# A change to a kernel

A Trainium2 kernel in raw Bass. Each change is traced through the code before it is run; then its result is given, and at the end why.

## The inputs

From the reference program:

~~~python
kernel_name = 'mk_xattn_ffn_d4_seqx_r8_1718f1'
~~~

The reference program's inputs, by name, type and shape:

~~~text
x: float32 [16, 128, 128]
ctx_1024: float32 [16, 128, 128]
L0_xattn_Wq: float32 [128, 128]
L0_xattn_Wkv: float32 [128, 256]
L0_xattn_Wproj: float32 [128, 128]
L0_xattn_q_gamma: float32 [8]
L0_xattn_k_gamma: float32 [8]
L0_ffn_weight: float32 [128, 128]
L0_ffn_ln_gamma: float32 [128]
L0_ffn_ln_beta: float32 [128]
L1_xattn_Wq: float32 [128, 8]
L1_xattn_bq: float32 [8]
L1_xattn_Wout: float32 [128, 128]
L1_xattn_bout: float32 [128]
L1_ffn_cn_w1: float32 [128, 128]
L1_ffn_cn_b1: float32 [128]
L1_ffn_cn_w2: float32 [128, 64]
L1_ffn_cn_b2: float32 [64]
L1_ffn_cn_w3: float32 [64, 32]
L1_ffn_cn_b3: float32 [32]
L1_ffn_cn_w4: float32 [32, 1]
L1_ffn_cn_b4: float32 [1]
L1_ffn_gc_w1: float32 [128, 64]
L1_ffn_gc_b1: float32 [64]
L1_ffn_gc_w2: float32 [64, 32]
L1_ffn_gc_b2: float32 [32]
L1_ffn_gc_w3: float32 [32, 1]
L1_ffn_gc_b3: float32 [1]
L1_ffn_adaptive_range: float32 [1]
L2_xattn_Wq: float32 [128, 128]
L2_xattn_bq: float32 [128]
L2_xattn_Wk: float32 [128, 128]
L2_xattn_bk: float32 [128]
L2_xattn_Wv: float32 [128, 128]
L2_xattn_bv: float32 [128]
L2_xattn_Wo: float32 [128, 128]
L2_xattn_bo: float32 [128]
L2_ffn_w1s: float32 [128, 512]
L2_ffn_w2s: float32 [128, 512]
L2_ffn_w3s: float32 [512, 128]
L2_ffn_W1: float32 [8, 128, 512]
L2_ffn_W2: float32 [8, 128, 512]
L2_ffn_W3: float32 [8, 512, 128]
L2_ffn_Wg: float32 [128, 8]
L3_xattn_Wq: float32 [128, 128]
L3_xattn_bq: float32 [128]
L3_xattn_Wk: float32 [128, 128]
L3_xattn_bk: float32 [128]
L3_xattn_Wv: float32 [128, 128]
L3_xattn_bv: float32 [128]
L3_xattn_Wo: float32 [128, 128]
L3_xattn_bo: float32 [128]
L3_ffn_w1: float32 [512, 128]
L3_ffn_b1: float32 [512]
L3_ffn_w2: float32 [128, 512]
L3_ffn_b2: float32 [128]
~~~

## The kernel

This version passes the check below. Parts that the changes do not touch are left out, as marked.

~~~python
from contextlib import ExitStack
import numpy as np
import concourse.bass as bass
from concourse import mybir
ALU = mybir.AluOpType
ACT = mybir.ActivationFunctionType
AX = mybir.AxisListType
F32 = mybir.dt.float32
BF16 = mybir.dt.bfloat16
I32 = mybir.dt.int32
U32 = mybir.dt.uint32
P = 128
B = 16
H, HD = 16, 8
CB = 4
# ... lines 16 to 33 left out
def past(n):
    return n + 1 + LEAD
# ... lines 36 to 56 left out
def make_constants():
# ... lines 58 to 84 left out
    c["first"] = np.broadcast_to(NE - np.arange(NE, dtype=np.float32), (P, NE))
    c["tile_rows"] = np.broadcast_to(P * np.arange(B, dtype=np.float32), (P, B))
    c["token"] = (P * np.arange(B)[None, :] + p[:, None]).astype(np.float32)
    c["no_token"] = (P * (B + np.arange(NX))[None, :] + p[:, None]).astype(np.float32)
    c["tile_no"] = np.broadcast_to(np.arange(NX, dtype=np.float32), (P, NX))
# ... lines 90 to 95 left out
ST_ATT = (0, 4, 6)
# ... lines 97 to 108 left out
def build_program(nc, I, out):
    with ExitStack() as ctx:
# ... lines 111 to 119 left out
        bank = [t[:, u, :] for t in (score_ps, *prob_ps, chain_ps) for u in range(2)]
# ... lines 121 to 128 left out
        identb = sb("identb", [P, P], BF16)
# ... lines 130 to 136 left out
        xn = sb("xn", [P, 2, CB, P])
# ... lines 138 to 263 left out
        s_xn, s_tr, s_xT = item("s_xn"), item("s_tr"), item("s_xT")
# ... lines 265 to 277 left out
        s_atp, s_atc, s_y, s_xup = item("s_atp"), item("s_atc"), item("s_y"), item("s_xup")
# ... lines 279 to 316 left out
        for l in (1, 2):
            wsrc += [I[f"{ATT[l]}_{w}"] for w in ("Wq", "Wk", "Wv", "Wo")]
        for i, s in enumerate(wsrc):
            (loads0 if i < 3 else loads).append((wraw[:, i, :], s))
        loads0 += [(gam[:, k, :], row(f"L0_xattn_{w}_gamma").broadcast_to([P, HD])) for k, w in enumerate("qk")]
        loads0.append(loads[0])
        del loads[0]
        for l in (1, 2):
            loads += [(colraw[:, 2 * l:2 * l + 1], col(f"{ATT[l]}_bq")),
                      (colraw[:, 2 * l + 1:2 * l + 2], col(f"{ATT[l]}_bk")),
                      (colraw[:, 5 + l:6 + l], col(f"{ATT[l]}_bv")),
                      (borow[:, l, :], row(f"{ATT[l]}_bo").broadcast_to([P, P]))]
        loads += [(w_c[:], I["L1_xattn_Wq"]), (bq_c[:], row("L1_xattn_bq").broadcast_to([P, HD]))]
        loads_mid = [(w_f0[:], I["L0_ffn_weight"]),
              (lncol[:, 0:1], col("L0_ffn_ln_gamma")), (lncol[:, 1:2], col("L0_ffn_ln_beta")),
              (wout_c[:], I["L1_xattn_Wout"]), (bout_c[:], row("L1_xattn_bout").broadcast_to([P, P]))]
        loads1 = [(CN[1], I["L1_ffn_cn_w1"]), (CN[2], I["L1_ffn_cn_w2"]), (CN[3][0:64, 0:32], I["L1_ffn_cn_w3"]),
# ... lines 334 to 339 left out
                  (b_l1[:, 3:4], row("L1_ffn_cn_b4").broadcast_to([P, 1])),
                  (b_l1[0:64, 4:5], col("L1_ffn_gc_b1")), (b_l1[0:32, 5:6], col("L1_ffn_gc_b2")),
                  (b_l1[:, 6:7], row("L1_ffn_gc_b3").broadcast_to([P, 1])),
                  (b_l1[:, 7:8], row("L1_ffn_adaptive_range").broadcast_to([P, 1]))]
# ... lines 344 to 353 left out
        loads7 = [(wb[:, 0, :].rearrange("p (k d) -> p k d", k=FK), w3rows(I["L3_ffn_w1"])), (wb[:, 1, :], I["L3_ffn_w2"]),
                  (b1row[:], row("L3_ffn_b1").broadcast_to([P, FF])), (b2row[:], row("L3_ffn_b2").broadcast_to([P, P]))]
# ... lines 356 to 367 left out
        def tjob(st, c):
            return 2 * c + 1 if st == 0 else NC * (1 + st) + c
# ... lines 370 to 408 left out
        def pe_rms_rows(pe, m):
            c, is_k = of_rms(m)
            xs = ctxT[:, c, :] if is_k else xT[:, c % 2, :]
            pe.wait_ge(s_xT, past(m))
# ... lines 413 to 436 left out
        def dve_normed(dve, ch, m):
# ... lines 438 to 441 left out
            dve.tensor_tensor(grouped(rn[:, m % 2, :]), grouped(normed_ps(m)[:]),
                              inv.rearrange("p (g l) -> p g l", g=8).unsqueeze(2).broadcast_to([P, 8, HD, 8]),
                              ALU.mult).then_inc(s_rms, 1)
        def pe_ctx_columns(pe, c):
            pe.wait_ge(s_ctx[c % 2], 16 * (c // 2 + 1))
            pe.wait_ge(s_xT, past(2 * c - 2))
# ... lines 448 to 450 left out
        def pe_x_columns(pe, c):
            pe.wait_ge(s_xn, past(c))
            pe.wait_ge(s_xT, past(2 * c - 1))
            for k in range(CB):
                mm = pe.transpose(bank[1][:, k * P:(k + 1) * P], xn[:, c % 2, k, :], ident)
            mm.then_inc(s_tr, 1)
        def act_prep_columns(act, t):
# ... lines 458 to 461 left out
            act.activation(ctxT[:, c, :] if t % 2 == 0 else xT[:, c % 2, :], bank[t % 2][:], ACT.Copy).then_inc(s_xT, 1)
# ... lines 463 to 521 left out
        def pe_maxT(pe, l, b):
# ... lines 523 to 526 left out
            for j in range(GH):
                mm = pe.transpose(o[:, j * P:(j + 1) * P], mpad[:, n % 2, j, :], identb[:])
# ... lines 529 to 546 left out
        def pe_values(pe, l, b, pair):
            n = B * l + b
            pe.wait_ge(s_exp, past(2 * n + pair))
            if pair == 0:
                pe.wait_ge(s_xup, past(upd(ST_ATT[l], max(b - 2, -1))))
# ... lines 552 to 586 left out
                              ALU.subtract).then_inc(s_mparts, 1)
        def max_parts(n, part):
            return mpad[:, n % 2].rearrange("p j (f r a w) -> p r w a f j", f=2, a=2, w=2)[:, 0, part]
        def heads_ps(n):
            return chain_of(n)[:, 2 * P:4 * P].rearrange("p (l w) -> p l w", w=OW)[:, :, 0:18].rearrange("p l (f w) -> p l f w", f=2)
        def dve_recip(dve, l, b):
            n = B * l + b
            dve.wait_ge(s_or, past(n))
            dve.reciprocal(rden[:].rearrange("p (l f) -> p l f", f=2), heads_ps(n)[:, :, :, HD]).then_inc(s_rden, 1)
        def dve_norm(dve, l, b):
            n = B * l + b
            dve.wait_ge(s_rden, past(n))
            dve.wait_ge(s_atp, past(n - 2))
            dve.tensor_tensor(att[:, n % 2, :].rearrange("p (l f d) -> p l f d", l=8, f=2), heads_ps(n)[:, :, :, 0:HD],
                              rden[:].rearrange("p (l f) -> p l f", f=2).unsqueeze(3).broadcast_to([P, 8, 2, HD]),
                              ALU.mult).then_inc(s_norm, 1)
        def dve_update(dve, l, b):
            n = B * l + b
            dve.wait_ge(s_y, past(n))
            if l > 0 and b == 0:
                dve.wait_ge(s_xb, l)
            dve.tensor_tensor(x_sb[:, b, :], x_sb[:, b, :], chain_of(n)[:, P:2 * P], ALU.add).then_inc(s_xup, 1)
        def dve_batch_stats(dve, ch, l, b):
            dve.wait_ge(s_xup, past(upd(ST_ATT[l], b)))
            ins = dve.bn_stats(stats_all[:, b, :], x_sb[:, b, :])
            if b % CB == CB - 1:
                ch.step(ins)
                dve_aggregate(dve, ch, range(b + 1 - CB, b + 1))
        def dve_aggregate(dve, ch, batches):
            for b in batches:
                ins = dve.bn_aggr(mv[:, b, :], stats_all[:, b, :])
            ch.step(ins)
            bs = slice(batches[0], batches[-1] + 1)
            dve.tensor_scalar(vareps[:, bs], mv[:, bs, 1], EPS, None, ALU.add).then_inc(s_var, len(batches))
        def dve_stats_of(dve, ch, batches):
            for b in batches:
                ins = dve.bn_stats(stats_all[:, b, :], x_sb[:, b, :])
            ch.step(ins)
            dve_aggregate(dve, ch, batches)
        def act_heads(act, l, b):
            n = B * l + b
            act.wait_ge(s_av, past(2 * n + 1))
            act.wait_ge(s_or, past(n - 2))
            act.activation(o_sb[:, n % 2, :], chain_of(n)[:, 0:2 * P], ACT.Copy).then_inc(s_oc, 1)
        def act_attT(act, l, b):
            n = B * l + b
            act.wait_ge(s_atp, past(n))
            act.wait_ge(s_y, past(n - 2))
            act.activation(attT[:, n % 2, :], chain_of(n)[:, 0:P], ACT.Copy).then_inc(s_atc, 1)
        def act_maxima(act, l, b):
            n = B * l + b
            act.wait_ge(s_mtp, past(n))
            act.wait_ge(s_st, past(2 * (2 * (n - 1) + 1) + 1))
            act.activation(maxrows[:], prob_ps[0][:, 0, 0:GH * P // 2].bitcast(BF16), ACT.Copy).then_inc(s_mt, 1)
        def act_exp(act, l, b, pair):
            n = B * l + b
            act.wait_ge(s_st, past(2 * (2 * n + pair) + 1))
            act.wait_ge(s_av, past(2 * (n - 1) + pair))
            act.activation(probs[:, pair, :], prob_ps[pair][:].rearrange("p f n -> p (f n)"), ACT.Exp,
# ... lines 646 to 652 stand in the diff
            columns(0)
            project(0)
            for c in range(1, NC):
                columns(c)
# ... lines 657 to 664 stand in the diff
            for c in range(NC):
                act_hi(act, qjob(l, c), bias)
                if c + 1 < NC:
                    act_columns(act, tjob(ST_ATT[l], c + 1), (c + 1) % 2)
                act_mid(act, qjob(l, c), bias)
                act_lo(act, qjob(l, c), bias)
        def queries_dve(dve, l, update):
            update(0)
            update(1)
            dve_rows(dve, ST_ATT[l], 0)
            dve_rows(dve, ST_ATT[l], 1)
            update(2)
            update(3)
            dve_rows(dve, ST_ATT[l], 2)
            dve_rows(dve, ST_ATT[l], 3)
        def permuted(t):
            return t.rearrange("p (l f d) -> p f d l", f=2, d=HD)
        def by_half(t):
            return t.rearrange("p (f d l) -> p f d l", f=2, d=HD)
        def late_job(j):
            return RMS_JOBS + j, j % NC, 1 + j // NC
        def late_weights_pe(pe):
            pe.wait_ge(s_w, 16 * len(loads))
            for k in range(4):
                pe.transpose(bank[4][:, k * P:(k + 1) * P], wraw[:, 8 + k, :], ident)
            pe.matmul(bank[5][:, 0:4], C["perm"], colraw[:, 2:6], start=True, stop=True).then_inc(s_wt, 1)
        def late_project_pe(pe, j):
            n, c, l = late_job(j)
            if j < K_JOBS:
                pe_project(pe, n, wk[:, l, :], ctxT[:, c, :])
            if j > 0:
                pe_less_mid(pe, n - 1)
        def late_values_pe(pe, j):
            n, c, l = late_job(j)
            pe_values_rows(pe, l, c)
        def late_less_hi_pe(pe, j):
            pe_less_hi(pe, RMS_JOBS + j)
        def late_weights_act(act):
            act.wait_ge(s_w, 16 * len(loads))
            act.wait_ge(s_const, 7)
            for w, k in ((wq, 0), (wk, 1)):
                act.activation(by_half(w[:, 1, :]), permuted(wraw[:, 4 + k, :]), ACT.Copy)
            for l in (1, 2):
                act.activation(bvb[:, l - 1, :], ones_sq[:], ACT.Copy, scale=colraw[:, 5 + l:6 + l])
        def late_weights2_act(act):
            act.wait_ge(s_wt, 1)
            for w, k in ((wq, 0), (wk, 1)):
                act.activation(by_half(w[:, 2, :]), permuted(bank[4][:, k * P:(k + 1) * P]), ACT.Copy)
            act.activation(wvo3[:].rearrange("p k n -> p (k n)"), bank[4][:, 2 * P:4 * P], ACT.Copy)
            act.activation(colbias[:, 2:6], bank[5][:, 0:4], ACT.Copy)
            act.drain().then_inc(s_wprep, 1)
            act.wait_ge(s_wprep, 1)
        def key_bias(j):
            l = 1 + j // NC
            return colbias[:, 2 * l + 1:2 * l + 2]
        def late_hi_act(act, j):
            n = RMS_JOBS + j
            if j < K_JOBS:
                act_hi(act, n, key_bias(j))
            if j > 0:
                act_lo(act, n - 1, key_bias(j - 1))
        def late_values_act(act, j):
            n, c, l = late_job(j)
            act_values(act, l, c)
        def late_mid_act(act, j):
            act_mid(act, RMS_JOBS + j, key_bias(j))
        def late_sp(sp, l, c):
            sp_store(sp, job_late(c, l), qk_dram[l][1, c])
            sp_values(sp, l, c)
        def late_stored(sp, l):
            for c in range(NC):
                stored(sp, job_late(c, l))
                values_stored(sp, vjob(l, c))
        def queries_sp(sp, l):
            for c in range(NC):
                sp_store(sp, qjob(l, c), qk_dram[l][0, c])
                stored(sp, qjob(l, c))
                sp_load(sp, l, c, 0)
        def batches(i):
            return [i + k if 0 <= i + k < B else None for k in (-2, -1, 0, 1)]
        def attention_pe(pe, l, near_end=None, tail=None):
            if l == 0:
                pe.wait_ge(s_xT, past(2 * NC - 1))
                pe.wait_ge(s_rms, past(RMS_JOBS - 1))
                pe.wait_ge(s_lo, past(RMS_JOBS - 1))
                pe.wait_ge(s_vb[0], past(NC - 1))
            else:
                pe.wait_ge(s_xT, past(tjob(ST_ATT[l], NC - 1)))
            pe.wait_ge(s_pad, l + 1)
            for i in range(-1, B + 2):
                two, one, this, ahead = batches(i)
                if one is not None:
# ... lines 757 to 762 stand in the diff
                    tail(pe)
                if near_end is not None and i == B - 1:
                    near_end(pe)
                if one is not None:
                    pe_values(pe, l, one, 0)
                if this is not None:
                    pe_maxT(pe, l, this)
                if one is not None:
# ... lines 771 to 776 stand in the diff
                    pe_scoresT(pe, l, this, 0)
                if two is not None:
                    pe_outproj(pe, l, two)
        def attention_dve(dve, ch, l, beside=None, waiting=None):
            if l == 0:
                dve.wait_ge(s_vb[0], past(NC - 1))
            dve.memset(chain_ps[:, :, 0:2 * P], 0.0).then_inc(s_pad, 1)
            for i in range(-1, B + 2):
                two, one, this, ahead = batches(i)
                if ahead is not None:
                    dve_max(dve, l, ahead, 0)
                if two is not None:
                    dve_recip(dve, l, two)
                    dve_norm(dve, l, two)
                if ahead is not None:
                    dve_max(dve, l, ahead, 1)
                if waiting is not None:
                    waiting(i)
                if two is not None:
                    dve_update(dve, l, two)
                if ahead is not None:
                    dve_maxhi(dve, l, ahead)
                if two is not None:
                    dve_batch_stats(dve, ch, l, two)
                if ahead is not None:
                    dve_maxlo(dve, l, ahead)
                if beside is not None:
                    beside(i)
        def attention_act(act, l):
            act.activation(table[:], eps6[:], ACT.Exp)
            for i in range(-1, B + 1):
                two, one, this, ahead = batches(i)
                if this is not None:
                    act_exp(act, l, this, 0)
                    act_exp(act, l, this, 1)
                if ahead is not None:
                    act_maxima(act, l, ahead)
                if one is not None:
                    act_attT(act, l, one)
                if this is not None:
                    act_heads(act, l, this)
                if l == 0 and i == B // 2:
                    late_weights_act(act)
                if l == 2 and i == B - 1:
                    act.activation(table[:], eps6[:], ACT.Gelu)
        def attention_sp(sp, l, c):
            sp.wait_ge(s_av, past(2 * (B * l + c * CB + CB - 1) + 1))
            sp_load_values(sp, l, c + 2)
        def next_keys_sp(sp, l, c):
            sp.wait_ge(s_av, past(2 * (B * l + c * CB + CB - 1) + 1))
            if l + 1 < 2:
                sp_load(sp, l + 1, c, 1)
            if c >= 2:
                sp_load_values(sp, l + 1, c - 2)
        def rstd_ready(eng, n, c):
            eng.wait_ge(s_rstd, past(NC * n + c))
        def pool_rstd_chunk(pool, n, c):
            cs = slice(c * CB, (c + 1) * CB)
            pool.wait_ge(s_var, past(B * n + c * CB + CB - 1))
            pool.tensor_tensor(rstd[:, cs], vareps[:, cs], neg_half[:, 0:CB], ALU.pow).then_inc(s_rstd, 1)
            rstd_ready(pool, n, c)
        def attention_pool(pool, l):
            n = norm(ST_ATT[l]) + 1
            for c in range(NC):
                if l == 0:
                    ffn0_pool_norm(pool, n, c)
                    if c < NC - 1:
                        ffn0_rows(pool, c)
                elif l == 1:
                    pool_rstd_chunk(pool, n, c)
                    if c == 1:
                        empty_rows_pool(pool)
                    moe_rows_pool(pool, c)
                else:
                    bit_pool_norm(pool, n, c)
                    if c < 2:
                        bit_pool_rows(pool, c)
                        bit_pool_residual(pool, c)
                        bit_pool_quant(pool, c)
                    if c == 2:
                        bit_pool_rows(pool, c)
        def dve_rows(dve, st, c):
            u = c % 2
            rstd_ready(dve, norm(st), c)
            dve.wait_ge(s_tr, past(tjob(st, c - 2) if st == 0 else tjob(st, c) - 2))
            for k in range(CB):
                b = c * CB + k
# ... lines 864 to 872 stand in the diff
        def act_columns(act, t, u):
            act.wait_ge(s_tr, past(t))
            act.activation(xT[:, u, :], bank[u][:], ACT.Copy).then_inc(s_xT, 1)
        def bank_used(st, c):
            return past(upd(st, (c - 2) * CB + CB - 1))
        def pe_rows(pe, st, c, w, n=P):
            u = c % 2
            pe.wait_ge(s_xT, past(tjob(st, c)))
            for k in range(CB):
                mm = pe.matmul(bank[2 + u][:, k * n:(k + 1) * n], xT[:, u, k * P:(k + 1) * P], w,
                               start=True, stop=True)
            mm.then_inc(s_rp, 1)
        def dve_update_chunk(dve, ch, st, c, rp, scale=None):
            u = c % 2
            dve.wait_ge(s_rp, past(rp))
            bs = slice(c * CB, (c + 1) * CB)
            src, xc = bank[2 + u][:], x_sb[:, bs, :].rearrange("p b d -> p (b d)")
            if scale is None:
                ins = dve.tensor_tensor(xc, xc, src, ALU.add)
            else:
                ins = dve.scalar_tensor_tensor(out=xc, in0=src, scalar=scale, in1=xc, op0=ALU.mult, op1=ALU.add)
            ins.then_inc(s_xup, CB)
            dve.wait_ge(s_xup, past(upd(st, c * CB + CB - 1)))
            dve_stats_of(dve, ch, range(c * CB, (c + 1) * CB))
        def flat(t):
            return t.rearrange("p b d -> p (b d)")
        def over(row, n):
            return row.unsqueeze(1).broadcast_to([P, n, row.shape[1]])
        def ffn0_pool_norm(pool, n, c):
            cs = slice(c * CB, (c + 1) * CB)
            pool.wait_ge(s_var, past(B * n + c * CB + CB - 1))
            def step(ins, k):
                ins.then_inc(s_fqs, 1)
                pool.wait_ge(s_fqs, 5 * c + k)
            step(pool.tensor_tensor(rstd[:, cs], vareps[:, cs], neg_half[:, 0:CB], ALU.pow), 1)
            step(pool.tensor_tensor(vareps[:, cs], mv[:, cs, 1], rstd[:, cs], ALU.mult), 2)
            step(pool.tensor_tensor(vareps[:, cs], vareps[:, cs], rstd[:, cs], ALU.mult), 3)
            step(pool.tensor_scalar(vareps[:, cs], vareps[:, cs], 1e-3, None, ALU.add), 4)
            step(pool.tensor_tensor(vareps[:, cs], vareps[:, cs], neg_half[:, 0:CB], ALU.pow), 5)
            pool.tensor_tensor(rs1[:, cs], rstd[:, cs], vareps[:, cs], ALU.mult).then_inc(s_rstd, 1)
            rstd_ready(pool, n, c)
        def ffn0_rows(dve, c):
            rstd_ready(dve, norm(ST_FFN0), c)
            dve.wait_ge(s_av, past(2 * (CB - 1) + 1))
            for b in range(c * CB, (c + 1) * CB):
                ins = dve.tensor_scalar(xall[:, b, :], x_sb[:, b, :], mv[:, b, 0:1], rs1[:, b:b + 1], ALU.subtract, ALU.mult)
            ins.then_inc(s_xn, 1)
        def ffn0_beside_attention(dve, ch):
            beta, gain = sc[:, 3:4], sc[:, 4:5]
            def at(i):
                if i == CB + 3:
                    dve.wait_ge(s_wmid, 16 * len(loads_mid))
                    dve.tensor_reduce(bsc[:, 6:7], w_f0[:], AX.X, ALU.add, apply_absolute_value=True)
                if i == 2 * CB:
                    bitw_dve_sums(dve)
            def waiting(i):
                if i == B - 1:
                    bitw_dve_scales(dve, ch)
                    ch.step(dve.tensor_scalar(beta, bank[0][:, 2:3], 1.0 / (P * P), None, ALU.mult))
# ... lines 932 to 940 left out
        def ffn0_dve(dve, ch):
            st = ST_FFN0
            def peak(c):
                dve.wait_ge(s_xT, past(tjob(st, c)))
# ... lines 945 to 975 left out
        def ffn0_columns_pe(pe, c):
            t = tjob(ST_FFN0, c)
            pe.wait_ge(s_xn, past(t - NC))
            pe.wait_ge(s_xT, past(t - 2))
# ... lines 980 to 993 left out
        def ffn0_pe(pe):
# ... lines 995 to 1002 left out
            pe.wait_ge(s_xup, past(upd(ST_ATT[0], B - 1)))
# ... lines 1004 to 1031 left out
        def ffn0_act(act):
            def columns(c):
                act.wait_ge(s_tr, past(tjob(ST_FFN0, c)))
                act.activation(xq0[:, c], bank[c % 2][:], ACT.Identity, scale=lncol[:, 0:1], bias=lncol[:, 1:2]).then_inc(s_xT, 1)
# ... lines 1036 to 1056 left out
        def columns_act(act, st):
            for c in range(NC):
                act_columns(act, tjob(st, c), c % 2)
        RP_CORR = NC
        def corr_dve(dve, ch):
            st = ST_CORR
            def q1_rows(c):
                dve.wait_ge(s_rp, past(RP_CORR + c))
                w = CB * HD
                dve.tensor_tensor(q1[:, c * w:(c + 1) * w].rearrange("p (b d) -> p b d", d=HD),
                                  bank[2 + c % 2][:, 0:w].rearrange("p (b d) -> p b d", d=HD),
                                  over(bq_c[:], CB), ALU.add).then_inc(s_q1, 1)
            q1_rows(0)
            dve_rows(dve, st, NC - 1)
            for c in range(1, NC):
                q1_rows(c)
            twist_weights(dve, ch)
            dve.wait_ge(s_act1, ACT1["kF"])
            dve.wait_ge(s_pe1, PE1["qF"])
            ch.step(dve.tensor_tensor(cprod, over(bank[7][:, 0:2 * P], 2), kab, ALU.mult))
            ch.step(dve.tensor_reduce(reim[:, 0:2], cprod, AX.X, ALU.add))
            dve.tensor_scalar(cwork[:, 0, :], C["dft"][:, 0:P], reim[:, 0:1], 1.0 / P, ALU.mult, ALU.mult)
            dve.tensor_scalar(cwork[:, 1, :], C["dft"][:, P:2 * P], reim[:, 1:2], -1.0 / P, ALU.mult, ALU.mult)
            dve.drain().then_inc(s_dve1, 1)
            dve.wait_ge(s_pe1, PE1["corr"])
            corr = crow[:]
            ch.step(dve.tensor_copy(corr, bank[7][:, 2 * P:3 * P]))
            top, colv, z = sc[:, 10:11], sc[:, 11:12], sc[:, 12:13]
            dve.tensor_reduce(top, corr, AX.X, ALU.max, negate=True).then_inc(s_dve1, 1)
            ch.step(dve.tensor_tensor(cwork[:, 2, :], corr, ident, ALU.mult))
            ch.step(dve.tensor_reduce(colv, cwork[:, 2, :], AX.X, ALU.add))
            ch.step(dve.scalar_tensor_tensor(out=cwork[:, 0, :], in0=corr, scalar=colv, in1=C["before"],
                                             op0=ALU.is_equal, op1=ALU.mult))
            dve.scalar_tensor_tensor(out=cwork[:, 1, :], in0=corr, scalar=colv, in1=cwork[:, 0, :],
                                     op0=ALU.is_lt, op1=ALU.add).then_inc(s_dve1, 1)
            dve.wait_ge(s_pe1, PE1["rank"])
            dve.wait_ge(s_act1, ACT1["corr_exp"])
            ch.step(dve.scalar_tensor_tensor(out=cwork[:, 0, :], in0=bank[7][:, 3 * P:4 * P], scalar=K_TOP - 0.5, in1=rolled[:],
                                             op0=ALU.is_lt, op1=ALU.mult))
            ch.step(dve.tensor_tensor(cprod[:, 0, :].rearrange("p (a n) -> p a n", a=2), over(cwork[:, 0, :], 2),
                                      C["dft"].rearrange("p (a n) -> p a n", a=2), ALU.mult))
            dve.tensor_reduce(z, cwork[:, 0, :], AX.X, ALU.add)
            ch.step(dve.tensor_reduce(reim[:, 2:4], cprod[:, 0, :].rearrange("p (a n) -> p a n", a=2), AX.X, ALU.add))
            ch.step(dve.reciprocal(z, z))
            ch.step(dve.tensor_scalar(reim[:, 2:4], reim[:, 2:4], z, 1.0 / P, ALU.mult, ALU.mult))
            ch.step(dve.tensor_scalar(cprod[:, 1, :], kab[:, 1, :], reim[:, 3:4], None, ALU.mult))
            dve.scalar_tensor_tensor(out=kf_ab[:], in0=kab[:, 0, :], scalar=reim[:, 2:3], in1=cprod[:, 1, :],
                                     op0=ALU.mult, op1=ALU.add).then_inc(s_dve1, 1)
            dve.wait_ge(s_pe1, PE1["rolled"])
            dve.tensor_copy(rolled[:], bank[7][:, 0:P]).then_inc(s_dve1, 1)
            dve.wait_ge(s_pe1, PE1["rolled_out"])
            dve.tensor_tensor(crow[:], bank[7][:, P:2 * P], bout_c[:], ALU.add).then_inc(s_dve1, 1)
            for c in range(NC):
                dve_update_chunk(dve, ch, st, c, RP_CORR + NC + c)
                if c > 0:
                    dve_rows(dve, ST_TWIST, c - 1)
            dve_rows(dve, ST_TWIST, NC - 1)
        s_q1 = item("s_q1")
        def corr_pe(pe):
            st = ST_CORR
            def rows(c):
                pe.wait_ge(s_q1, past(c - 2))
                if c < 2:
# ... lines 1120 to 1126 stand in the diff
                for k in range(CB):
                    mm = pe.matmul(bank[2 + u][:, k * P:(k + 1) * P], C["sel8"][r, k * P:(k + 1) * P], crow[r, :],
                                   start=True, stop=True, tile_position=(32 * c, 0))
                mm.then_inc(s_rp, 1)
            columns(0)
            late_project_pe(pe, 3)
            columns(1)
            rows(0)
            late_values_pe(pe, 3)
            columns(2)
            rows(1)
            late_less_hi_pe(pe, 3)
            columns(3)
            rows(2)
            rows(3)
            late_project_pe(pe, 4)
            pe.wait_ge(s_q1, past(NC - 1))
            pe.wait_ge(s_act1, ACT1["kF"])
            for k in range(2):
                mm = pe.matmul(bank[7][:, k * P:(k + 1) * P], C["dft"][:, k * P:(k + 1) * P], q1[:], start=True, stop=True)
            mm.then_inc(s_pe1, 1)
            late_values_pe(pe, 4)
            late_less_hi_pe(pe, 4)
            pe.wait_ge(s_dve1, DVE1["corr_terms"])
            for k in range(2):
                mm = pe.matmul(bank[7][:, 2 * P:3 * P], mean_sq[:], cwork[:, k, :], start=k == 0, stop=k == 1)
            mm.then_inc(s_pe1, 1)
            late_project_pe(pe, 5)
            pe.wait_ge(s_dve1, DVE1["corr_G"])
            pe.matmul(bank[7][:, 3 * P:4 * P], ones_sq[:], cwork[:, 1, :], start=True, stop=True).then_inc(s_pe1, 1)
            late_values_pe(pe, 5)
            late_less_hi_pe(pe, 5)
            late_project_pe(pe, 6)
            pe.wait_ge(s_dve1, DVE1["corr_w"])
            for k in range(2):
                mm = pe.matmul(bank[7][:, 0:P], C["dft"][:, k * P:(k + 1) * P], kf_ab[:, k * P:(k + 1) * P],
                               start=k == 0, stop=k == 1)
            mm.then_inc(s_pe1, 1)
            pe.wait_ge(s_wmid, 16 * len(loads_mid))
            pe.wait_ge(s_dve1, DVE1["rolled_sb"])
            pe.matmul(bank[7][:, P:2 * P], rolled[:], wout_c[:], start=True, stop=True).then_inc(s_pe1, 1)
            pe.wait_ge(s_dve1, DVE1["corr_out"])
            update(0)
            update(1)
            late_values_pe(pe, 6)
            late_less_hi_pe(pe, 6)
            update(2)
            late_project_pe(pe, 7)
            update(3)
            late_values_pe(pe, 7)
            late_less_hi_pe(pe, 7)
            for c in range(NC):
                if c == 2:
                    late_project_pe(pe, K_JOBS)
                pe_columns(pe, tjob(ST_TWIST, c), c % 2, xn)
            pe.wait_ge(s_lo, past(RMS_JOBS + K_JOBS - 1))
            pe.wait_ge(s_vb[2], past(NC - 1))
        def corr_act(act):
            def columns(c):
                act_columns(act, tjob(ST_CORR, c), c % 2)
# ... lines 1187 to 1191 left out
            late_mid_act(act, 3)
            columns(3)
            late_hi_act(act, 4)
            late_values_act(act, 4)
            late_mid_act(act, 4)
            act.wait_ge(s_dve1, DVE1["corr_negmax"])
            act.activation(rolled[:], crow[:], ACT.Exp, bias=sc[:, 10:11]).then_inc(s_act1, 1)
            late_hi_act(act, 5)
            late_values_act(act, 5)
            late_mid_act(act, 5)
            late_hi_act(act, 6)
            late_values_act(act, 6)
            late_mid_act(act, 6)
            late_hi_act(act, 7)
            late_values_act(act, 7)
            late_mid_act(act, 7)
            twist_columns_act(act, 0)
            twist_columns_act(act, 1)
            late_hi_act(act, K_JOBS)
            twist_columns_act(act, 2)
            twist_columns_act(act, 3)
        def twist_columns_act(act, c):
            act.wait_ge(s_tr, past(tjob(ST_TWIST, c)))
            act.activation(xcols[:, c * CW:(c + 1) * CW], bank[c % 2][:], ACT.Copy).then_inc(s_xT, 1)
        def twist_weights(dve, ch):
            dve.wait_ge(s_w1, 16 * len(loads1))
            for k in range(2):
                w, r = (CN[4], GC[3])[k], (64, 32)[k]
                ch.step(dve.tensor_scalar(w, ones_sq[0:r, :], w4c[0:r, k:k + 1], None, ALU.mult))
            ch.step(dve.tensor_scalar(b_l1[:, 3:4], b_l1[:, 3:4], 0.5, None, ALU.mult))
            ch.step(dve.tensor_scalar(b_l1[:, 6:7], b_l1[:, 6:7], 0.5, None, ALU.mult))
        def twist_dve(dve, ch):
            st = ST_TWIST
            ar = b_l1[:, 7:8]
            for c in range(NC):
                dve.wait_ge(s_xT, past(tjob(st, c)))
                dve.tensor_reduce(gx[:, 0, c * CB:(c + 1) * CB], xall[:, c * CB:(c + 1) * CB, :], AX.X, ALU.add)
            ch.step(dve.drain())
            dve.tensor_scalar(gx[:, 0, :], gx[:, 0, :], 1.0 / P, None, ALU.mult).then_inc(s_dve1, 1)
            dve.wait_ge(s_act1, ACT1["g3"])
            ch.step(dve.tensor_scalar(acoef[:], gx[:, 3, :], ar, 0.7, ALU.mult, ALU.mult))
            ch.step(dve.tensor_scalar(acoef[:], acoef[:], 0.1, None, ALU.add))
            ch.step(dve.tensor_scalar(sc[:, 13:14], ar, 0.3, None, ALU.mult))
            dve.drain().then_inc(s_dve1, 1)
            for y in range(CYCLES):
                if y == 1:
                    bit_b1_parts(dve, ch)
                for c in range(NC):
                    n, u = NC * y + c, c % 2
                    cols = xcols[:, c * CW:(c + 1) * CW]
                    t3 = tf[:, u, :].rearrange("p (b t) -> p b t", b=CB)
                    dve.wait_ge(s_g4, past(n))
                    ch.step(dve.scalar_tensor_tensor(out=t3, in0=t3, scalar=sc[:, 13:14],
                                                     in1=acoef[:, c * CB:(c + 1) * CB].unsqueeze(2).broadcast_to([P, CB, P]),
                                                     op0=ALU.mult, op1=ALU.add))
                    dve.wait_ge(s_twp, past(n))
                    ch.step(dve.tensor_tensor(tws[:, u, :], bank[6 + u][:], tf[:, u, :], ALU.mult))
                    dve.tensor_tensor(cols, cols, tws[:, u, :], ALU.add).then_inc(s_cyc, 1)
        def twist_update(dve, ch, c):
# ... lines 1251 to 1256 stand in the diff
                pe.matmul(bank[5][0:w.shape[1], 0:B], w, gx[0:w.shape[0], k, :], start=True, stop=True).then_inc(s_pe1, 1)
            pe.wait_ge(s_act1, ACT1["g3"])
            pairs = NC // 2 * CYCLES
            def cols(n, k):
                c = 2 * (n % 2) + k
                return xcols[:, c * CW:(c + 1) * CW]
            def first(n, k):
                pe.wait_ge(s_cyc, past(2 * (n - 2) + k))
                pe.wait_ge(s_g1, past(2 * (n - 1) + k))
                pe.matmul(bank[2 + k][:], CN[1], cols(n, k), start=True, stop=True).then_inc(s_c1, 1)
            for n in range(pairs + 1):
                m = n - 1
                if n < pairs:
                    first(n, 0)
                if n > 0:
                    pe.wait_ge(s_g2, past(m))
                    pe.wait_ge(s_g3, past(m - 1))
                    pe.matmul(bank[0][0:64, :], CN[3], h2[:], start=True, stop=True).then_inc(s_c3, 1)
                if n < pairs:
                    first(n, 1)
                if n > 0:
                    pe.wait_ge(s_g3, past(m))
                    pe.wait_ge(s_g4, past(2 * (m - 1) + 1))
                    for k in range(2):
                        r = slice(32 * k, 32 * k + 32)
                        pe.matmul(bank[4 + k][:], CN[4][r, :], h3[r, :], start=True, stop=True).then_inc(s_c4, 1)
                    for k in range(2):
                        pe.wait_ge(s_cyc, past(2 * (m - 1) + k))
                        pe.matmul(bank[6 + k][:], C["twist"], cols(m, k), start=True, stop=True).then_inc(s_twp, 1)
                if n < pairs:
                    pe.wait_ge(s_g1, past(2 * n + 1))
                    pe.wait_ge(s_g2, past(n - 1))
                    for k in range(2):
                        pe.matmul(bank[1][64 * k:64 * k + 64, :], CN[2], h1[:, k, :], start=True, stop=True).then_inc(s_c2, 1)
            for c in range(NC):
# ... lines 1292 to 1297 stand in the diff
                    mm = pe.transpose(bank[2 + u][:, k * P:(k + 1) * P], xall[:, b, :], ident)
                mm.then_inc(s_rp, 1)
        def twist_act(act):
            st = ST_TWIST
            for k, (m, f, s) in enumerate(((64, ACT.Gelu, 1.0), (32, ACT.Gelu, 1.0), (P, ACT.Tanh, 0.5))):
                act.wait_ge(s_pe1, PE1[f"g{k + 1}"])
                act.activation(gx[0:m, k + 1, :], bank[5][0:m, 0:B], f, bias=b_l1[0:m, 4 + k:5 + k], scale=s).then_inc(s_act1, 1)
            pairs = NC // 2 * CYCLES
            def first(n, k):
                act.wait_ge(s_c1, past(2 * n + k))
                act.activation(h1[:, k, :], bank[2 + k][:], ACT.Gelu, bias=b_l1[:, 0:1]).then_inc(s_g1, 1)
            for n in range(pairs + 1):
                m = n - 1
                if n < pairs:
                    first(n, 0)
                if n > 0:
                    act.wait_ge(s_c3, past(m))
                    act.activation(h3, bank[0][0:64, :], ACT.Gelu, bias=b_l1[0:64, 2:3]).then_inc(s_g3, 1)
                if n < pairs:
                    first(n, 1)
                if n > 0:
                    for k in range(2):
                        act.wait_ge(s_c4, past(2 * m + k))
                        act.wait_ge(s_cyc, past(2 * (m - 1) + k))
                        act.activation(tf[:, k, :], bank[4 + k][:], ACT.Tanh, bias=b_l1[:, 3:4], scale=0.5).then_inc(s_g4, 1)
                if n < pairs:
                    act.wait_ge(s_c2, past(2 * n + 1))
                    act.activation(h2[:], bank[1][:], ACT.Gelu, bias=b_l1[:, 1:2]).then_inc(s_g2, 1)
        def bitw_dve_sums(dve):
            dve.wait_ge(s_w7, 16 * len(loads7))
            dve.tensor_reduce(bsc[:, 0:2], wb[:], AX.X, ALU.add, apply_absolute_value=True).then_inc(s_dve1, 1)
        def bitw_dve_scales(dve, ch):
            dve.wait_ge(s_pe1, PE1["means"])
            ch.step(dve.tensor_scalar(bsc[:, 2:4], bank[0][:, 0:2], 1.0 / (P * FF), 1e-5, ALU.mult, ALU.max))
            ch.step(dve.reciprocal(bsc[:, 4:6], bsc[:, 2:4]))
        def bitw_dve_ternary(dve, ch, k):
            ch.step(dve.tensor_scalar(wbt[:, k, :], wb[:, k, :], bsc[:, 4 + k:5 + k], 0.5, ALU.mult, ALU.is_gt))
            ch.step(dve.tensor_scalar(wb[:, k, :], wb[:, k, :], bsc[:, 4 + k:5 + k], -0.5, ALU.mult, ALU.is_lt))
            ins = dve.tensor_tensor(wbt[:, k, :], wbt[:, k, :], wb[:, k, :], ALU.subtract)
            if k == 0:
                ch.step(ins)
            else:
                ins.then_inc(s_dve1, 1)
        def bitw_act_copies(act):
            act.wait_ge(s_pe1, PE1["bit_wT"])
            act.activation(w1T[:], bank[2][:, 0:FF // 2].bitcast(BF16), ACT.Copy)
            act.activation(w2T[:], bank[2][:, FF // 2:FF].bitcast(BF16), ACT.Copy)
            act.drain().then_inc(s_act1, 1)
        def bit_b1_parts(dve, ch):
            a, rest = wbt[:, 1, :], wb[:, 0, :]
            neg = C["b1_terms"]
            ch.step(dve.tensor_copy(a, b1row[:]))
            ch.step(dve.scalar_tensor_tensor(out=rest, in0=a, scalar=neg[:, 0:1], in1=b1row[:], op0=ALU.mult, op1=ALU.add))
            ch.step(dve.tensor_copy(a, rest))
            ch.step(dve.scalar_tensor_tensor(out=b1p, in0=a, scalar=neg[:, 1:2], in1=rest, op0=ALU.mult, op1=ALU.add))
        def bitw_pe_transpose(pe):
            pe.wait_ge(s_dve1, DVE1["bit_tern"])
            for k in range(2):
                o = bank[2][:, k * FF // 2:(k + 1) * FF // 2].bitcast(BF16)
                for f in range(FK):
                    mm = pe.transpose(o[:, f * P:(f + 1) * P], wbt[:, k, f * P:(f + 1) * P], identb[:])
# ... lines 1359 to 1366 left out
        def moe_route_dve(dve, ch):
# ... lines 1368 to 1375 left out
            dve.tensor_copy(rowx_token, C["token"].unsqueeze(2))
# ... lines 1377 to 1381 left out
            def of_batch(v):
                return v.unsqueeze(2).broadcast_to([P, B, NE])
# ... lines 1384 to 1402 left out
            ch.step(dve.tensor_tensor(cm, n_e.unsqueeze(2).broadcast_to([P, NE, B]), over(C["tile_rows"], NE), ALU.is_gt))
# ... lines 1404 to 1422 left out
            ch.step(dve.tensor_tensor(x3, C["tile_no"].unsqueeze(2).broadcast_to([P, NX, NE]), over(e1, NX), ALU.is_ge))
# ... lines 1424 to 1433 left out
        def moe_columns_pe(pe, c):
            t = tjob(ST_MOE, c)
            pe.wait_ge(s_xn, past(t - NC))
            pe.wait_ge(s_xT, past(t - 2))
# ... lines 1438 to 1443 left out
        def moe_shared_pe(pe):
            st = ST_MOE
            def logits(c):
                pe.wait_ge(s_xT, past(tjob(st, c)))
# ... lines 1448 to 1451 left out
            def up(g):
# ... lines 1453 to 1455 left out
                if g < 2:
                    pe.wait_ge(s_xup, past(upd(ST_ATT[1], B - 2 + g)))
# ... lines 1458 to 1536 left out
        def moe_act(act):
            def columns(c):
                act.wait_ge(s_tr, past(tjob(ST_MOE, c)))
                act.activation(xcols[:, c * CW:(c + 1) * CW], bank[c % 2][:], ACT.Copy).then_inc(s_xT, 1)
# ... lines 1541 to 1618 left out
        def empty_rows_pool(pool):
# ... lines 1620 to 1625 left out
            pool.tensor_copy(empty.bitcast(U32).rearrange("p (n w) -> p n w", w=RW)[:, :, P:RW],
                             C["no_token"].unsqueeze(2)).then_inc(s_empty, 1)
# ... lines 1628 to 1649 left out
        def bit_rows(c):
            return xn[:, c] if c < 2 else ctx_in[:, c - 2]
# ... lines 1652 to 1720 left out
        def bit_columns_pe(pe, c):
            t = tjob(ST_BIT, c)
            pe.wait_ge(s_xn, past(t - NC))
            pe.wait_ge(s_xT, past(t - 2))
# ... lines 1725 to 1732 left out
        def bit_pe(pe):
            st = ST_BIT
            def recs(c):
                pe.wait_ge(s_brp, c + 1)
                pe.wait_ge(s_brr, max(c - 1, 0))
                if c < 2:
                    pe.wait_ge(s_xup, past(upd(ST_ATT[2], B - 2 + c)))
                pe.transpose(rec_ps(c), rp[:, c % 2].rearrange("p k r -> p (k r)"), identb[:]).then_inc(s_brt, 1)
            def inner(n):
                c, k = n // CB, n % CB
                if k == 0:
                    pe.wait_ge(s_xT, past(tjob(st, c)))
# ... lines 1745 to 1782 left out
        def bit_act(act):
# ... lines 1784 to 1794 left out
            def x_columns(c):
                act.wait_ge(s_tr, past(tjob(st, c)))
                act.activation(xqT[:, c % 2, :], bank[c % 2][:], ACT.Copy, bias=-MAGIC).then_inc(s_xT, 1)
# ... lines 1798 to 1832 left out
        def bit_pool_residual(pool, c):
# ... lines 1834 to 1836 left out
            pool.wait_ge(s_xup, past(upd(ST_ATT[2], c * CB + CB - 1)))
            pool.tensor_tensor(xall[:, xs, :], x_sb[:, xs, :], over(b2row[:], CB), ALU.add).then_inc(s_bx2, 1)
        def bit_pool_quant(pool, c):
# ... lines 1840 to 1849 left out
            step(pool.tensor_copy(rp[:, u, :, 0:3], rec.unsqueeze(2).broadcast_to([P, CB, 3])), 1)
            step(pool.tensor_tensor(rest, rec, rp[:, u, :, 0], ALU.subtract), 2)
            step(pool.tensor_copy(rp[:, u, :, 3:5], rest.unsqueeze(2).broadcast_to([P, CB, 2])), 3)
# ... lines 1853 to 1874 left out
        def _(sp):
# ... lines 1876 to 1934 left out
        def _(pool):
# ... lines 1936 to 1957 left out
            after_att = [norm(st) + 1 for st in ST_ATT]
            for n in range(norm(ST_BIT) + 1):
# ... lines 1960 to 1962 left out
                for l in range(3):
                    if n == norm(ST_ATT[l]):
                        if l > 0:
                            pool.wait_ge(s_xn, past(tjob(ST_ATT[l], NC - 1) - NC))
# ... lines 1967 to 1973 left out
        def _(act):
# ... lines 1975 to 2005 left out
        def _(dve):
            ch = Chain(dve, s_dve)
            dve.wait_ge(s_cst, 16)
            dve.tensor_copy(identb[:], ident)
# ... lines 2010 to 2014 left out
            dve.tensor_tensor(by_half(wkg[:]), by_half(wk[:, 0, :]),
                              gam[:, 0, :].unsqueeze(1).unsqueeze(3).broadcast_to([P, 2, HD, 8]), ALU.mult).then_inc(s_wprep0, 1)
# ... lines 2017 to 2051 left out
        def _(pe):
# ... lines 2053 to 2098 left out
~~~

## The check

Each version is built for the chip and then run in the instruction-level simulator with its race detector on. The run must end, and the outputs must be finite and agree with the reference within bounds. A version can fail by a data race, a semaphore race, a deadlock, NaN or inf, wrong values, a read of memory that it has not written, or a refusal by the build. The simulator fills memory that was never written with NaN and refuses most reads of bytes that still belong to an earlier tile.

## Change 1, to the kernel above

~~~diff
--- before.py
+++ after.py
@@ -646,7 +646,9 @@
                            scale=float(1 / np.sqrt(HD))).then_inc(s_exp, 1)
         def queries_pe(pe, l):
             def columns(c):
-                pe_columns(pe, tjob(ST_ATT[l], c), c % 2, xn)
+                pe_columns(pe, tjob(ST_ATT[l], c), c % 2, xn, (0, 5, 46)[l] if c == 0 else 3)
+                if c == 0:
+                    pe_fill(pe, 3, 6)
             def project(c):
                 pe.wait_ge(s_xT, past(tjob(ST_ATT[l], c)))
                 pe_project(pe, qjob(l, c), wq[:, l, :], xT[:, c % 2, :])
@@ -657,8 +659,11 @@
                 pe_less_hi(pe, qjob(l, c - 1))
                 project(c)
                 pe_less_mid(pe, qjob(l, c - 1))
+            pe_fill(pe, 3, 2)
             pe_less_hi(pe, qjob(l, NC - 1))
+            pe_fill(pe, 3, 2)
             pe_less_mid(pe, qjob(l, NC - 1))
+            pe_fill(pe, 10, 2)
         def queries_act(act, l):
             bias = colbias[:, 2 * l:2 * l + 1]
             act_columns(act, tjob(ST_ATT[l], 0), 0)
@@ -757,6 +762,8 @@
                     pe_scoresT(pe, l, one, 1)
                 if ahead is not None:
                     pe_scores(pe, l, ahead, 0)
+                if i < 0:
+                    pe_fill(pe, 4, 3)
                 if two is not None:
                     pe_rows_of_heads(pe, l, two)
                 if tail is not None and i == B + 1:
@@ -771,6 +778,8 @@
                     pe_values(pe, l, one, 1)
                 if ahead is not None:
                     pe_scores(pe, l, ahead, 1)
+                if i < 0:
+                    pe_fill(pe, 4, 3)
                 if two is not None:
                     pe_attT(pe, l, two)
                 if this is not None:
@@ -864,9 +873,13 @@
                 ins = dve.tensor_scalar(xn[:, u, k, :], x_sb[:, b, :], mv[:, b, 0:1], rstd[:, bass.ds(b, 1)],
                                         ALU.subtract, ALU.mult)
             ins.then_inc(s_xn, 1)
-        def pe_columns(pe, t, u, src):
+        def pe_fill(pe, n, b):
+            for _ in range(n):
+                pe.matmul(bank[b][:], identb[:], identb[:].unsqueeze(1).broadcast_to([P, CB, P]), start=True, stop=True)
+        def pe_columns(pe, t, u, src, fill=0):
+            pe.wait_ge(s_xT, past(t - 2))
+            pe_fill(pe, fill, u)
             pe.wait_ge(s_xn, past(t - NC))
-            pe.wait_ge(s_xT, past(t - 2))
             for k in range(CB):
                 mm = pe.transpose(bank[u][:, k * P:(k + 1) * P], src[:, u, k, :], ident)
             mm.then_inc(s_tr, 1)
@@ -1120,7 +1133,7 @@
                     pe.wait_ge(s_xup, past(upd(ST_FFN0, (c + 2) * CB + CB - 1)))
                 pe_rows(pe, st, c, w_c[:], HD)
             def columns(c):
-                pe_columns(pe, tjob(st, c), c % 2, xn)
+                pe_columns(pe, tjob(st, c), c % 2, xn, (0, 3, 5, 3)[c])
             def update(c):
                 u, r = c % 2, slice(32 * c, 32 * c + 32)
                 pe.wait_ge(s_xup, bank_used(st, c))
@@ -1251,6 +1264,7 @@
             dve_update_chunk(dve, ch, ST_TWIST, c, RP_CORR + 2 * NC + c)
         def twist_pe(pe):
             st = ST_TWIST
+            pe_fill(pe, 8, 5)
             for k in range(3):
                 pe.wait_ge(s_dve1, DVE1["gmean"]) if k == 0 else pe.wait_ge(s_act1, ACT1[f"g{k}"])
                 w = GC[k + 1]
@@ -1292,6 +1306,7 @@
                 u = c % 2
                 pe.wait_ge(s_cyc, past(NC * (CYCLES - 1) + c))
                 pe.wait_ge(s_g4, past(NC * CYCLES - 1))
+                pe_fill(pe, (0, 0, 9, 3)[c], 0)
                 pe.wait_ge(s_xup, bank_used(st, c))
                 for k in range(CB):
                     b = c * CB + k
~~~

### Trace

1. Hunks in order.
 - `queries_pe`: `columns(c)` passes a fill count, `(0, 5, 46)[l]` at c=0 and 3 otherwise, into bank c % 2. `pe_fill(pe, 3, 6)` follows at c=0.
 - `queries_pe` tail: fills of 3, 3 and 10 into bank 2.
 - `attention_pe`: two fills of 4 into bank 3 when i < 0.
 - `pe_fill` is new: `identb` times a broadcast `identb` into a whole bank, start and stop both true. `pe_columns` now waits on s_xT, fills bank u, then waits on s_xn.
 - `corr_pe`: fills (0, 3, 5, 3) into banks 0, 1, 0, 1.
 - `twist_pe`: 8 fills into bank 5 at entry, and (0, 0, 9, 3) into bank 0 near the end.
 No semaphore increment, buffer or pool changes.

2. Is the new instruction legal? Stationary `identb` is [128,128] bf16. Moving is [P, 4, 128] with a zero middle step, 512 columns. Output is `bank[b][:]`, one 2 KiB bank of fp32 (`act_columns` copies a whole `bank[u][:]` into four 128-column blocks). The Trainium skill's limits are a moving operand of 128×512 and one bank per matmul; both are met exactly. The output is two-dimensional and the moving operand three-dimensional, with equal element counts; no printed line shows the builder refusing that. The middle dim is a free dim, so no partition step is involved.

3. Is `identb` written before the first fill? `dve.tensor_copy(identb[:], ident)` is near the head of the DVE block. The earliest nonzero fill on the printed calls is in attention 0 at i = -1, behind `pe.wait_ge(s_rms, past(RMS_JOBS - 1))`, whose increments come from later DVE instructions. The DVE queue is strict FIFO. The values are 0 and 1, so no NaN arises.

4. Bank map: `bank` runs over score_ps, prob_ps pairs, chain_ps. Banks 0,1 are scores; 2,3 are prob_ps[0]; 4,5 are prob_ps[1]; 6,7 are the chain.

5. Does swapping the waits in `pe_columns` create a deadlock? Both waits still precede the transposes and neither follows a new increment. s_xT for t-2 depends on an earlier transpose job, already issued on PE. No cycle.

6. Corr columns, t = 12 + c. c=0: no fill. c=1: t=13, waits for s_xT of job 11, which is FFN0 columns c=3, the last use of bank 1 as a column bank. c=2: waits for job 12, the ACT copy out of bank 0, then fills bank 0. c=3: waits for job 13, bank 1. For c=1, could FFN0 hold something else in bank 1? Parts of FFN0 are left out; the printed updates read bank 2 + u. Nothing printed conflicts.

7. Twist entry, bank 5. Is ACT still reading it? Just before, `corr_pe` ends with `pe.wait_ge(s_lo, past(RMS_JOBS + K_JOBS - 1))` and `pe.wait_ge(s_vb[2], past(NC - 1))`, so the last late key and value jobs have been read out. The next writer is PE itself, `pe.matmul(bank[5][0:w.shape[1], 0:B], ...)` with start=True, in program order. Closed.

8. Twist end, bank 0. Its last contents are the c3 product, read by ACT `act.activation(h3, bank[0][0:64, :], ...)`, which increments s_g3. In trip n = pairs, m = pairs - 1, PE executes `pe.wait_ge(s_g3, past(m))` before c4. So the 9 fills at c=2 and 3 at c=3 meet no reader. Bank 1's last reader increments s_g2, and `pe.wait_ge(s_g2, past(m))` in that same trip covers it.

9. Queries l=1, columns(0): t = 20. s_xT for job 18 is done and bank 0 is free by step 8, so 5 fills are safe before s_xn. columns(1): bank 1 is free by step 8. columns(2): waits for job 20, the ACT copy of bank 0. columns(3): job 21, bank 1.

10. Bank 6 fill after columns(0), l=1. The prior reader is DVE's `tws` product. Twist PE waited `s_cyc` for c=0..3 of the last cycle, and the s_cyc increment follows the `ch.step` of that product. The next foreign writer is `dve.memset(chain_ps[:, :, 0:2 * P], 0.0)`, which names no PE semaphore. Can it meet the fill? DVE first runs `dve_rows(dve, ST_ATT[l], 3)`, which waits s_tr past tjob(st,3)-2 = tjob(st,1), the columns(1) transposes. These come after the fill on PE, and the Trainium skill says MATMULs complete in program order. So the fill is finished before the memset, and the zero padding is not overwritten by it.

11. Fills in bank 2 at the queries tail. Does an update still read bank 2? `dve_update_chunk` reads bank 2 + c % 2, and update(3) precedes dve_rows(3) on DVE; columns(3) waited on that s_xn. Closed for updates. Could a projection live in bank 2 between less_hi and less_mid? `pe_project` is left out. Corr runs `late_project_pe` while banks 2 and 3 carry q1 rows and residual updates, 0 and 1 carry columns, and 7 carries the transform; the same function serves the queries. That points to projections in 4, 5 or 6, not 2. If one were in 6, the bank 6 fill comes before project(0), so it would still be harmless.

12. Fills in bank 3 in attention, i = -1: `batches(-1)` gives two, one, this = None and ahead = 0. No maxT, scoresT or values of this attention has been issued, so prob_ps holds none of its data yet. For l=0, PE has waited on s_xT, s_rms, s_lo and s_vb. For l=1 and 2, update(3) finished before columns(3). At i=0 scoresT writes over the bank from PE, in order. ACT's remaining act_lo reads projection banks, by step 11 not bank 3.

13. Written bits: each fill sets start, clearing and then setting the bits of its bank. A later matmul without start would accumulate on the fill. Printed later writers of banks 0, 2 and 5 are transposes or start=True matmuls. In bank 6 the previous occupant for l=1 was also a full-bank start=True matmul, so the bit state is the same as before. The flags in `pe_values` are left out.

14. Queries l=2: t = 28, s_xT job 26 is MoE columns c=2, from bank 0. The 46 fills now precede the s_xn wait. Does MoE read bank 0 after its columns? The expert lines are left out. `up(g)` for g < 2 waits on the chain update, so it uses banks 6 and 7, perhaps among others; no printed line shows a final MoE result in bank 0. Bank 6 is filled only after the s_xn wait for rows 0, behind update(0) and update(1). This is the least covered spot.

15. Weighing: no fault is found in the printed lines. The riskiest new access is the 46-fill run into bank 0 ahead of s_xn, supported by `pe.wait_ge(s_xT, past(t - 2))` for its column use. Second is bank 6 against the DVE memset, closed by the s_tr wait in `dve_rows`. The forecast is a pass, with remaining doubt about a PSUM race in the unseen MoE code.

Verdict before the run: it passes the check (chance of passing: 80 in 100).

### Result

The version passed the check. It also gave the right result on a Trainium2 chip.

## Why change 1 passed

A near version failed with a data race:

~~~text
PsumBankConflict: PSUM bank conflict (core 0): DVE READ(prob_ps0) and the earlier PE WRITE(prob_ps0) both use PSUM bank 2, partitions 0-31, and nothing orders them: the earlier instruction is PE instruction #1425 and engine DVE is only synchronized with PE instructions through #1406.
Prior Instruction I-7379 :  PE Matmult out=[dt.float32@prob_ps0_set:[[1024, 128], [1, 512]]] in=[dt.bfloat16@identb_set:[[128, 128], [0, 4], [1, 128]], dt.bfloat16@identb_set:[[128, 128], [1, 128]]] start_tensor_calc=True stop_tensor_calc=True tile_size=(128, 128) tile_position=(0, 0) 
[cut]
~~~

From that version to this one:

~~~diff
--- before.py
+++ after.py
@@ -647,6 +647,7 @@
         def queries_pe(pe, l):
             def columns(c):
-                pe_columns(pe, tjob(ST_ATT[l], c), c % 2, xn, (0, 5, 46)[l] if c == 0 else 0)
-                pe_fill(pe, 3, 2)
+                pe_columns(pe, tjob(ST_ATT[l], c), c % 2, xn, (0, 5, 46)[l] if c == 0 else 3)
+                if c == 0:
+                    pe_fill(pe, 3, 6)
             def project(c):
                 pe.wait_ge(s_xT, past(tjob(ST_ATT[l], c)))
~~~

After `columns(0)` the fill needs a bank that no other engine still uses. PE has then waited only for row chunk 0. In `queries_dve` that chunk follows `update(0)` and `update(1)`, while `update(2)` comes later. `dve_update_chunk` reads `bank[2 + u]` with u = c % 2, so chunk 2 is still waiting in bank 2.

The near version issued `pe_fill(pe, 3, 2)` after every `columns(c)`. Its message names a whole-bank `identb` matmul into bank 2 followed by a DVE read that nothing orders after it. The DVE instruction is not named; likely it is `update(2)`, whose data the fill would also overwrite.

This version puts the three extra matmuls into bank 6, only at c == 0. For l = 1, bank 6 was last read by the `tws` product. The `s_cyc` increment follows that product's `ch.step`, and PE waited for it at the end of `twist_pe`. The later memset of `chain_ps` follows `dve_rows` 3, whose `s_tr` wait covers `columns(1)`, issued after the fill. For c > 0 the fills go to bank c % 2, behind `pe.wait_ge(s_xT, past(t - 2))`.

The deciding rule is the Trainium skill's PSUM page: two engines must not use one bank and quadrant at once. The message reports the same conflict.

The trace in hindsight. Step 10 decided it: it closed bank 6 against the earlier `tws` read and the later memset, and step 11 named the DVE updates that read `bank[2 + c % 2]`. Recounted: tjob(4, 0) = 20 and tjob(6, 0) = 28, with 18 and 26 as the jobs waited on.

Step 11 placed the projections by inference ("points to projections in 4, 5 or 6"), step 14 inferred MoE's use of banks 0, 6 and 7, and steps 6 and 13 leaned on unprinted FFN0 lines and flags in `pe_values`. The pass settles these for the simulated run, and the separate chip run gave the right result; neither shows the left-out lines.

To carry over. When dummy matmuls are added to keep PE busy, list for each target PSUM bank the last reader on another engine and the wait that PE has already passed for it. A wait for chunk 0 does not free a bank that still holds chunk 2.
